# First layer's neighbour sums: edge indexing, per-window count matrices on TensorE, and a branch to the old chunked path

A Trainium2 kernel in raw Bass, reviewed for correctness before it was run.

## The reference

~~~python
import numpy as np
import jax
import jax.numpy as jnp
def _softmax(x, axis=-1):
    return jax.nn.softmax(x, axis=axis)
def _gelu(x):
    return jax.nn.gelu(x, approximate=True)
def _silu(x):
    return jax.nn.silu(x)
def _sigmoid(x):
    return jax.nn.sigmoid(x)
def _layernorm(x, axis=-1, eps=1e-05):
    m = jnp.mean(x, axis=axis, keepdims=True)
    v = jnp.var(x, axis=axis, keepdims=True)
    return (x - m) / jnp.sqrt(v + eps)
def _scatter_add(tgt, idx, src, axis=0):
    return tgt.at[idx].add(src)
def _segment_sum(src, seg, n):
    return jax.ops.segment_sum(src, seg, n)
kernel_name = 'mk_gnn_preln_d2_gnn_r8_e0a30c'
def setup_inputs(seed: int=0):
    np.random.seed(seed)
    _w = jnp.asarray
    def _rec_inputs():
        import jax
        import jax.numpy as jnp
        _gk = jax.random.key(seed)
        x = -0.0005121 + 1.001 * jax.random.normal(jax.random.fold_in(_gk, 1), (6250, 64), jnp.float32)
        _s = jax.random.randint(jax.random.fold_in(_gk, 2), (100000,), 0, 6250, jnp.int32)
        _d = jax.random.randint(jax.random.fold_in(_gk, 3), (100000,), 0, 6250, jnp.int32)
        _loop = jnp.arange(6250, dtype=jnp.int32)
        src = jnp.concatenate([_s, _d, _loop])
        dst = jnp.concatenate([_d, _s, _loop])
        _o = jnp.argsort(dst, stable=True)
        src = src[_o]
        dst = dst[_o]
        edge_attr3_2x64 = jax.random.uniform(jax.random.fold_in(_gk, 12), (206250, 2, 64), jnp.float32, 0.0, 1)
        return (x, src, dst, edge_attr3_2x64)
    x, src, dst, edge_attr3_2x64 = _rec_inputs()
    def _L0_gnn_setup():
        import jax, jax.numpy as jnp
        import numpy as np
        N_NODES = 6250
        N_EDGES = 100000
        IN_FEAT = 64
        OUT_FEAT = 64
        key = jax.random.key(seed)
        k_h, k_src, k_dst, k_w = jax.random.split(key, 4)
        h = jax.random.normal(k_h, (N_NODES, IN_FEAT), dtype=jnp.float32)
        src = jax.random.randint(k_src, (N_EDGES,), 0, N_NODES, dtype=jnp.int64)
        dst = jax.random.randint(k_dst, (N_EDGES,), 0, N_NODES, dtype=jnp.int64)
        W = jax.random.normal(k_w, (2 * IN_FEAT, OUT_FEAT), dtype=jnp.float32) * (1.0 / np.sqrt(2 * IN_FEAT))
        b = jnp.zeros((OUT_FEAT,), dtype=jnp.float32)
        return {'h': h, 'src': src, 'dst': dst, 'W': W, 'b': b}
    _L0_gnn_all = _L0_gnn_setup()
    _L0_gnn_in = {k: v for k, v in _L0_gnn_all.items() if k in ('W', 'b')}
    del _L0_gnn_all
    def _L1_gnn_setup():
        import jax, jax.numpy as jnp
        import numpy as np
        BETA = 0.2
        GAMMA = 0.95
        N_NODES = 12500
        N_EDGES = 200000
        D = 64
        key = jax.random.key(seed)
        k1, k2, k3, k4 = jax.random.split(key, 4)
        z = jax.random.normal(k1, (N_NODES, D), dtype=jnp.float32)
        e = jax.random.uniform(k2, (N_EDGES, 2, D), dtype=jnp.float32)
        src = jax.random.randint(k3, (N_EDGES,), 0, N_NODES, dtype=jnp.int64)
        dst = jax.random.randint(k4, (N_EDGES,), 0, N_NODES, dtype=jnp.int64)
        return {'z': z, 'e': e, 'src': src, 'dst': dst}
    _L1_gnn_all = _L1_gnn_setup()
    _L1_gnn_in = {k: v for k, v in _L1_gnn_all.items() if k in ()}
    del _L1_gnn_all
    return {'x': x, 'src': src, 'dst': dst, 'edge_attr3_2x64': edge_attr3_2x64, 'L0_gnn_W': _L0_gnn_in['W'], 'L0_gnn_b': _L0_gnn_in['b']}
def reference(x, src, dst, edge_attr3_2x64, L0_gnn_W, L0_gnn_b):
    import jax
    import jax.numpy as jnp
    def _L0_gnn_ref(h, src, dst, W, b):
        import jax, jax.numpy as jnp
        import numpy as np
        N_NODES = 6250
        N_EDGES = 100000
        IN_FEAT = 64
        OUT_FEAT = 64
        msgs = h[src]
        summed = jax.ops.segment_sum(msgs, dst, num_segments=N_NODES)
        deg = jax.ops.segment_sum(jnp.ones((src.shape[0],), h.dtype), dst, num_segments=N_NODES)
        h_N = summed / jnp.maximum(deg, 1.0)[:, None]
        h_total = jnp.concatenate([h, h_N], axis=1)
        return h_total @ W + b
    def _L1_gnn_ref(z, e, src, dst):
        import jax, jax.numpy as jnp
        import numpy as np
        BETA = 0.2
        GAMMA = 0.95
        N_NODES = 12500
        N_EDGES = 200000
        D = 64
        n = z.shape[0]
        zmax = jnp.max(z, axis=-1, keepdims=True)
        e0 = e[:, 0, :]
        e1 = e[:, 1, :]
        q = GAMMA * zmax[src] * e1 + e0
        sum_q = jax.ops.segment_sum(q, dst, num_segments=n)
        sum_ac = jax.ops.segment_sum(e1, dst, num_segments=n)
        z_new = BETA * z + (1.0 - BETA) * sum_q / (sum_ac + 1e-06)
        deg = jax.ops.segment_sum(jnp.ones(dst.shape, dtype=z.dtype), dst, num_segments=n)
        return jnp.where(deg[:, None] > 0, z_new, z)
    h = jnp.maximum(_layernorm(x, axis=-1), 0.0)
    x = x + _L0_gnn_ref(h, src, dst, L0_gnn_W, L0_gnn_b)
    h = jnp.maximum(_layernorm(x, axis=-1), 0.0)
    x = x + _L1_gnn_ref(h, edge_attr3_2x64, src, dst)
    return x
_drawn_inputs = setup_inputs
def setup_inputs(seed=0):
    import zlib
    import numpy as np
    out = dict(_drawn_inputs(seed))
    spreads = {'L0_gnn_b': (0.0, 0.1)}
    factors = {}
    for name, (base, spread) in spreads.items():
        noise = np.random.default_rng([zlib.crc32(name.encode()), seed]).standard_normal(out[name].shape)
        drawn = base * np.exp(spread * noise) if base else spread * noise
        out[name] = jnp.asarray(drawn.astype(out[name].dtype))
    for name, factor in factors.items():
        out[name] = (out[name] * factor).astype(out[name].dtype)
    return out
~~~

## The kernel before

This version passed the check below.

~~~python
from contextlib import ExitStack
import concourse.bass as bass
from concourse import mybir
from concourse.alu_op_type import AluOpType as ALU
ACT = mybir.ActivationFunctionType
AX = mybir.AxisListType
F32 = mybir.dt.float32
BF16 = mybir.dt.bfloat16
I32 = mybir.dt.int32
U32 = mybir.dt.uint32
P = 128
N = 6250
E = 206250
D = 64
F2 = 2 * D
T = (N + P - 1) // P
NP = T * P
TAIL = N - (T - 1) * P
H1 = D + 1
EPS = 1e-5
BETA = 0.2
GAMMA = 0.95
GC = 125
GN = E // GC
TG = 7
assert GC * GN == E and T % TG == 0
def layernorm_relu(nc, dve, act_done, dve_done, xin, hout, tmp, stat, n):
    steps = [n]
    def step(ins):
        steps[0] += 1
        ins.then_inc(dve_done, 1)
        dve.wait_ge(dve_done, steps[0])
    mean, ssq, rstd = stat[:, 0, :], stat[:, 1, :], stat[:, 3, :]
    step(nc.vector.reduce_sum(mean, xin, AX.X))
    step(nc.vector.tensor_scalar(mean, mean, 1.0 / D, None, ALU.mult))
    step(nc.vector.tensor_tensor(hout, xin, mean.unsqueeze(2).to_broadcast([P, T, D]), ALU.subtract))
    return step, ssq, rstd
def build(nc, x, src, dst, edge, W, b, out):
    ctx = ExitStack()
    with ctx:
        def sb(name, shape, dt=F32):
            return ctx.enter_context(nc.sbuf_tensor(name, shape, dt))
        def sem(name):
            return ctx.enter_context(nc.semaphore(name))
        mem = dict(
            xs=sb("xs", [P, T, D]), h=sb("h", [P, T, H1]), tmp=sb("tmp", [P, T, D]), stat=sb("stat", [P, 4, T]),
            ident=sb("ident", [P, P]), W=sb("W_sb", [P, D]), bias=sb("bias", [P, D]),
            sums=sb("sums", [P, T, F2]), z=sb("z", [P, T]), deg=sb("deg", [P, T]), eps=sb("eps", [P, 1]))
        for name, shape in (("h_dram", [NP, H1]), ("acc1_dram", [NP, H1]), ("z_dram", [NP, 1]), ("acc2_dram", [NP, F2])):
            mem[name] = nc.dram_tensor(name, shape, F32).ap()
        prepare(nc, ctx, sem, mem, x, W, b)
        general_sums(nc, ctx, sem, sb, mem, src, dst, edge, 1)
        update_nodes(nc, ctx, sem, sb, mem)
        general_sums(nc, ctx, sem, sb, mem, src, dst, edge, 2)
        write_result(nc, ctx, sem, sb, mem, out)
def prepare(nc, ctx, sem, m, x, W, b):
    tail_zero, x_in, w_in = sem("tail_zero"), sem("x_in"), sem("w_in")
    id_zero, id_done = sem("id_zero"), sem("id_done")
    xv = x[0:(T - 1) * P, :].rearrange("(t p) f -> p t f", p=P)
    ln_dve, ln_act = sem("ln1_dve"), sem("ln1_act")
    eps_set, ones_set = sem("eps_set"), sem("ones_set")
    with nc.Block() as block:
        @block.sync
        def _(sp):
            sp.dma_start(m["xs"][:, 0:T - 1, :], xv).then_inc(x_in, 16)
            sp.wait_ge(tail_zero, 1)
            sp.dma_start(m["xs"][0:TAIL, T - 1, :], x[(T - 1) * P:N, :]).then_inc(x_in, 16)
            sp.dma_start(m["W"][:], W).then_inc(w_in, 16)
            sp.dma_start(m["bias"][:], b.rearrange("(o f) -> o f", o=1).to_broadcast([P, D])).then_inc(w_in, 16)
            sp.wait_ge(w_in, 32)
        @block.gpsimd
        def _(pool):
            nc.gpsimd.memset(m["xs"][:, T - 1, :], 0.0).then_inc(tail_zero, 1)
            nc.gpsimd.memset(m["eps"][:], EPS).then_inc(eps_set, 1)
            nc.gpsimd.memset(m["h"][:, :, D:H1], 1.0).then_inc(ones_set, 1)
            nc.gpsimd.memset(m["ident"][:], 0.0).then_inc(id_zero, 1)
            pool.wait_ge(id_zero, 1)
            nc.gpsimd.affine_select(out=m["ident"][:], in_=m["ident"][:], compare_op=ALU.not_equal, fill=1.0,
                                    base=0, pattern=[[-1, P]], channel_multiplier=1).then_inc(id_done, 1)
        @block.vector
        def _(dve):
            dve.wait_ge(x_in, 32)
            normalize_dve(nc, dve, ln_dve, ln_act, m["xs"][:], m["h"][:, :, 0:D], m)
        @block.scalar
        def _(act):
            act.wait_ge(eps_set, 1)
            normalize_act(nc, act, ln_dve, ln_act, m["h"][:, :, 0:D], m)
def normalize_dve(nc, dve, ln_dve, ln_act, xin, hout, m):
    mean, ssq, std, rstd = (m["stat"][:, i, :] for i in range(4))
    nc.vector.reduce_sum(ssq, xin, AX.X).then_inc(ln_dve, 1)
    dve.wait_ge(ln_dve, 1)
    nc.vector.tensor_scalar(mean, ssq, 1.0 / D, None, ALU.mult).then_inc(ln_dve, 1)
    dve.wait_ge(ln_dve, 2)
    nc.vector.tensor_tensor(hout, xin, mean.unsqueeze(2).to_broadcast([P, T, D]), ALU.subtract).then_inc(ln_dve, 1)
    dve.wait_ge(ln_act, 1)
    nc.vector.reduce_sum(ssq, m["tmp"][:], AX.X).then_inc(ln_dve, 1)
    dve.wait_ge(ln_act, 2)
    nc.vector.reciprocal(rstd, std).then_inc(ln_dve, 1)
    dve.wait_ge(ln_dve, 5)
    nc.vector.scalar_tensor_tensor(out=hout, in0=hout, scalar=0.0, in1=rstd.unsqueeze(2).to_broadcast([P, T, D]),
                                   op0=ALU.max, op1=ALU.mult).then_inc(ln_dve, 1)
def normalize_act(nc, act, ln_dve, ln_act, hout, m):
    act.wait_ge(ln_dve, 3)
    nc.scalar.activation(m["tmp"][:], hout, ACT.Square).then_inc(ln_act, 1)
    act.wait_ge(ln_dve, 4)
    nc.scalar.activation(m["stat"][:, 2, :], m["stat"][:, 1, :], ACT.Sqrt, bias=m["eps"][:], scale=1.0 / D).then_inc(ln_act, 1)
def general_sums(nc, ctx, sem, sb, m, src, dst, edge, layer):
    R = H1 if layer == 1 else F2
    n = f"g{layer}_"
    acc = m["acc1_dram"] if layer == 1 else m["acc2_dram"]
    idx = sb(n + "idx", [GC, 2], I32)
    dstf = sb(n + "dstf", [GC, 1])
    same = sb(n + "same", [GC, GC])
    vals = sb(n + "vals", [GC, R])
    old = sb(n + "old", [GC, R])
    new = sb(n + "new", [GC, R])
    zero = sb(n + "zero", [P, R])
    zsrc = sb(n + "zsrc", [GC, 1])
    dst_row = ctx.enter_context(nc.psum_tensor(n + "dst_row", [GC, GC], F32))
    total = ctx.enter_context(nc.psum_tensor(n + "total", [GC, R], F32))
    names = ["zeroed", "table_out", "acc_zeroed", "acc_written", "idx_in", "edge_in", "rows_in", "dst_cast", "row_ready",
             "same_ready", "vals_ready", "scaled", "sum_ready", "new_ready", "sums_in",
             "gather_begun", "scatter_begun"]
    s = {k: sem(n + k) for k in names}
    srcv = src.rearrange("(c o) -> c o", o=1)
    dstv = dst.rearrange("(c o) -> c o", o=1)
    edgev = edge.rearrange("e a f -> e (a f)")
    per_chunk_loads = 32
    rows_per_chunk = 32
    with nc.Block() as block:
        @block.sync
        def _(sp):
            if layer == 1:
                sp.dma_start(m["h_dram"].rearrange("(t p) f -> p t f", p=P), m["h"][:]).then_inc(s["table_out"], 16)
            else:
                sp.dma_start(m["z_dram"].rearrange("(t p) o -> p t o", p=P), m["z"][:].unsqueeze(2), allow_slow_non_contiguous=True).then_inc(s["table_out"], 16)
            sp.wait_ge(s["zeroed"], 1)
            sp.dma_start(acc.rearrange("(t p) f -> p t f", p=P), zero[:].unsqueeze(1).to_broadcast([P, T, R])).then_inc(s["acc_zeroed"], 16)
            sp.wait_ge(s["acc_zeroed"], 16)
            sp.wait_ge(s["table_out"], 16)
            def load(i):
                sp.dma_start(idx[:, 0:1], srcv[bass.ds(i * GC, GC), :]).then_inc(s["idx_in"], 16)
                sp.dma_start(idx[:, 1:2], dstv[bass.ds(i * GC, GC), :]).then_inc(s["idx_in"], 16)
                if layer == 2:
                    sp.dma_start(vals[:], edgev[bass.ds(i * GC, GC), :]).then_inc(s["edge_in"], 16)
            load(0)
            with sp.Fori(1, GN) as i:
                sp.wait_ge(s["acc_written"], 16 * i)
                load(i)
            sp.wait_ge(s["acc_written"], 16 * GN)
            out = m["sums"][:, :, 0:R]
            sp.dma_start(out, acc.rearrange("(t p) f -> p t f", p=P)).then_inc(s["sums_in"], 16)
            sp.wait_ge(s["sums_in"], 16)
        @block.gpsimd
        def _(pool):
            nc.gpsimd.memset(zero[:], 0.0).then_inc(s["zeroed"], 1)
            with pool.Fori(0, GN) as i:
                pool.wait_ge(s["idx_in"], 32 * i + 32)
                pool.sem_inc(s["gather_begun"], 1)
                if layer == 1:
                    pool.indirect_dma_start(vals[:], None, m["h_dram"], bass.IndirectOffsetOnAxis(idx[:, 0:1].bitcast(U32), 0)).then_inc(s["rows_in"], 16)
                else:
                    pool.indirect_dma_start(zsrc[:], None, m["z_dram"], bass.IndirectOffsetOnAxis(idx[:, 0:1].bitcast(U32), 0)).then_inc(s["rows_in"], 16)
                pool.indirect_dma_start(old[:], None, acc, bass.IndirectOffsetOnAxis(idx[:, 1:2].bitcast(U32), 0)).then_inc(s["rows_in"], 16)
                pool.wait_ge(s["new_ready"], i + 1)
                pool.sem_inc(s["scatter_begun"], 1)
                pool.indirect_dma_start(acc, bass.IndirectOffsetOnAxis(idx[:, 1:2].bitcast(U32), 0), new[:], None).then_inc(s["acc_written"], 16)
        @block.vector
        def _(dve):
            with dve.Fori(0, GN) as i:
                dve.wait_ge(s["idx_in"], 32 * i + 32)
                nc.vector.tensor_copy(dstf[:], idx[:, 1:2]).then_inc(s["dst_cast"], 1)
                dve.wait_ge(s["row_ready"], i + 1)
                nc.vector.tensor_scalar(same[:], dst_row[:], dstf[:], None, ALU.is_equal).then_inc(s["same_ready"], 1)
                dve.wait_ge(s["rows_in"], 32 * i + 32)
                if layer == 2:
                    dve.wait_ge(s["edge_in"], 16 * i + 16)
                    nc.vector.scalar_tensor_tensor(out=vals[:, 0:D], in0=vals[:, D:F2], scalar=zsrc[:], in1=vals[:, 0:D],
                                                   op0=ALU.mult, op1=ALU.add).then_inc(s["vals_ready"], 1)
                dve.wait_ge(s["sum_ready"], i + 1)
                nc.vector.tensor_tensor(new[:], total[:], old[:], ALU.add).then_inc(s["new_ready"], 1)
        @block.tensor
        def _(pe):
            with pe.Fori(0, GN) as i:
                pe.wait_ge(s["dst_cast"], i + 1)
                nc.tensor.matmul(dst_row[:], dstf[:].to_broadcast([GC, GC]), m["ident"][0:GC, 0:GC], start=True, stop=True).then_inc(s["row_ready"], 1)
                pe.wait_ge(s["same_ready"], i + 1)
                if layer == 1:
                    pe.wait_ge(s["rows_in"], 32 * i + 32)
                else:
                    pe.wait_ge(s["vals_ready"], i + 1)
                nc.tensor.matmul(total[:], same[:], vals[:], start=True, stop=True).then_inc(s["sum_ready"], 1)
def update_nodes(nc, ctx, sem, sb, m):
    cat = sb("cat", [P, TG, F2])
    catT = sb("catT", [P, TG, P])
    rdeg = sb("rdeg", [P, T])
    psT = ctx.enter_context(nc.psum_tensor("psT", [P, 8, P], F32))
    psY = ctx.enter_context(nc.psum_tensor("psY", [P, 8, D], F32))
    deg_done, rdeg_done, bias_added, h_copied, n_scaled = (sem(k) for k in ("deg_done", "rdeg_done", "bias_added", "h_copied", "n_scaled"))
    turned, turned_out, projected, x_updated = (sem(k) for k in ("turned", "turned_out", "projected", "x_updated"))
    ln_dve, ln_act, z_max = sem("ln2_dve"), sem("ln2_act"), sem("z_max")
    with nc.Block() as block:
        @block.vector
        def _(dve):
            nc.vector.tensor_copy(m["deg"][:].unsqueeze(2), m["sums"][:, :, D:H1]).then_inc(deg_done, 1)
            dve.wait_ge(deg_done, 1)
            nc.vector.tensor_scalar(rdeg[:], m["deg"][:], 1.0, None, ALU.max).then_inc(rdeg_done, 1)
            dve.wait_ge(rdeg_done, 1)
            nc.vector.reciprocal(rdeg[:], rdeg[:]).then_inc(rdeg_done, 1)
            nc.vector.tensor_tensor(m["xs"][:], m["xs"][:], m["bias"][:].unsqueeze(1).to_broadcast([P, T, D]), ALU.add).then_inc(bias_added, 1)
            dve.wait_ge(rdeg_done, 2)
            nc.vector.tensor_tensor(m["sums"][:, :, 0:D], m["sums"][:, :, 0:D], rdeg[:].unsqueeze(2).to_broadcast([P, T, D]), ALU.mult).then_inc(n_scaled, 1)
            dve.wait_ge(bias_added, 1)
            dve.wait_ge(n_scaled, 1)
            with dve.Fori(0, T // TG) as g:
                nc.vector.tensor_copy(cat[:, :, 0:D], m["h"][:, bass.ds(g * TG, TG), 0:D]).then_inc(h_copied, 1)
                nc.vector.tensor_copy(cat[:, :, D:F2], m["sums"][:, bass.ds(g * TG, TG), 0:D]).then_inc(h_copied, 1)
                dve.wait_ge(projected, g + 1)
                xg = m["xs"][:, bass.ds(g * TG, TG), :]
                nc.vector.tensor_tensor(xg, xg, psY[:, 0:TG, :], ALU.add).then_inc(x_updated, 1)
            dve.wait_ge(x_updated, T // TG)
            normalize_dve(nc, dve, ln_dve, ln_act, m["xs"][:], m["h"][:, :, 0:D], m)
            dve.wait_ge(ln_dve, 6)
            nc.vector.tensor_reduce(m["z"][:], m["h"][:, :, 0:D], AX.X, ALU.max).then_inc(z_max, 1)
            dve.wait_ge(z_max, 1)
            nc.vector.tensor_scalar(m["z"][:], m["z"][:], GAMMA, None, ALU.mult).then_inc(z_max, 1)
        @block.tensor
        def _(pe):
            with pe.Fori(0, T // TG) as g:
                pe.wait_ge(h_copied, 2 * g + 2)
                for k in range(TG):
                    last = nc.tensor.transpose(psT[:, k, :], cat[:, k, :], m["ident"][:])
                last.then_inc(turned, 1)
                pe.wait_ge(turned_out, g + 1)
                for k in range(TG):
                    last = nc.tensor.matmul(psY[:, k, :], catT[:, k, :], m["W"][:], start=True, stop=True)
                last.then_inc(projected, 1)
        @block.scalar
        def _(act):
            with act.Fori(0, T // TG) as g:
                act.wait_ge(turned, g + 1)
                nc.scalar.copy(catT[:], psT[:, 0:TG, :]).then_inc(turned_out, 1)
            normalize_act(nc, act, ln_dve, ln_act, m["h"][:, :, 0:D], m)
def write_result(nc, ctx, sem, sb, m, out):
    coef = sb("coef", [P, T])
    den, coef_done, ratio, summed, stored = (sem(k) for k in ("den", "coef_done", "ratio", "summed", "stored"))
    q, ac = m["sums"][:, :, 0:D], m["sums"][:, :, D:F2]
    h = m["h"][:, :, 0:D]
    with nc.Block() as block:
        @block.vector
        def _(dve):
            nc.vector.tensor_scalar(ac, ac, 1e-6, None, ALU.add).then_inc(den, 1)
            nc.vector.tensor_scalar(coef[:], m["deg"][:], 0.0, BETA, ALU.is_equal, ALU.max).then_inc(coef_done, 1)
            dve.wait_ge(den, 1)
            nc.vector.reciprocal(ac, ac).then_inc(den, 1)
            dve.wait_ge(coef_done, 1)
            nc.vector.tensor_tensor(h, h, coef[:].unsqueeze(2).to_broadcast([P, T, D]), ALU.mult).then_inc(coef_done, 1)
            dve.wait_ge(den, 2)
            nc.vector.scalar_tensor_tensor(out=q, in0=q, scalar=1.0 - BETA, in1=ac, op0=ALU.mult, op1=ALU.mult).then_inc(ratio, 1)
            dve.wait_ge(coef_done, 2)
            nc.vector.tensor_tensor(h, h, m["xs"][:], ALU.add).then_inc(coef_done, 1)
            dve.wait_ge(ratio, 1)
            dve.wait_ge(coef_done, 3)
            nc.vector.tensor_tensor(m["tmp"][:], h, q, ALU.add).then_inc(summed, 1)
        @block.sync
        def _(sp):
            sp.wait_ge(summed, 1)
            sp.dma_start(out[0:(T - 1) * P, :].rearrange("(t p) f -> p t f", p=P), m["tmp"][:, 0:T - 1, :]).then_inc(stored, 16)
            sp.dma_start(out[(T - 1) * P:N, :], m["tmp"][0:TAIL, T - 1, :]).then_inc(stored, 16)
            sp.wait_ge(stored, 32)
_INS = ['x', 'src', 'dst', 'edge_attr3_2x64', 'L0_gnn_W', 'L0_gnn_b']
def kernel(**inputs):
    import numpy as _np
    import concourse.bacc as _bacc
    from concourse import mybir as _mybir
    from concourse.bass_utils import run_bass_kernel_spmd as _run
    nc = _bacc.Bacc("TRN2", target_bir_lowering=False, num_devices=1)
    arrays, args = {}, []
    for name in _INS:
        a = _np.ascontiguousarray(inputs[name])
        arrays[f"in_{name}_dram"] = a
        args.append(nc.dram_tensor(f"in_{name}_dram", a.shape, _mybir.dt.from_np(a.dtype), kind="ExternalInput").ap())
    out = nc.dram_tensor("out_0_dram", (N, D), F32, kind="ExternalOutput").ap()
    build(nc, *args, out)
    r = _run(nc, [arrays], core_ids=[0])
    return r.results[0]["out_0_dram"]
~~~

## The change

The first layer's 1650 serial gather, add and scatter chunks are replaced by dense work. A new stage packs each sorted edge into a key and finds where each window of 8 destination nodes starts. It also tests whether the edges are sorted and every window fits in 384 of them. For regular graphs the kernel then builds one-hot matrices per window and multiplies them into source-by-destination counts. Those counts times the normalized features, already in SBUF, give the sums and degrees; irregular graphs take the old path.

~~~diff
--- before.py
+++ after.py
@@ -23,19 +23,28 @@
 GC = 125
 GN = E // GC
 TG = 7
 assert GC * GN == E and T % TG == 0
-def layernorm_relu(nc, dve, act_done, dve_done, xin, hout, tmp, stat, n):
-    steps = [n]
-    def step(ins):
-        steps[0] += 1
-        ins.then_inc(dve_done, 1)
-        dve.wait_ge(dve_done, steps[0])
-    mean, ssq, rstd = stat[:, 0, :], stat[:, 1, :], stat[:, 3, :]
-    step(nc.vector.reduce_sum(mean, xin, AX.X))
-    step(nc.vector.tensor_scalar(mean, mean, 1.0 / D, None, ALU.mult))
-    step(nc.vector.tensor_tensor(hout, xin, mean.unsqueeze(2).to_broadcast([P, T, D]), ALU.subtract))
-    return step, ssq, rstd
+WD = 8
+WT = P // WD
+WN = T * WT
+WV = 3
+WE = WV * P
+KW = T * WD
+KS = 512
+WS = 4
+OS = 2
+BS = 4
+WNP = 7 * P
+AR, AC = 110, 1875
+LR = 375
+LN = E // LR
+assert AR * AC == E and LN * LR == E and AC % LR == 0 and KW < KS and WN < WNP
+SK = 8
+SE = SK * P
+SN = (E + SE - 1) // SE
+SW = 64
+SO = SN * SE - E
 def build(nc, x, src, dst, edge, W, b, out):
     ctx = ExitStack()
     with ctx:
         def sb(name, shape, dt=F32):
@@ -47,10 +56,20 @@
             ident=sb("ident", [P, P]), W=sb("W_sb", [P, D]), bias=sb("bias", [P, D]),
             sums=sb("sums", [P, T, F2]), z=sb("z", [P, T]), deg=sb("deg", [P, T]), eps=sb("eps", [P, 1]))
         for name, shape in (("h_dram", [NP, H1]), ("acc1_dram", [NP, H1]), ("z_dram", [NP, 1]), ("acc2_dram", [NP, F2])):
             mem[name] = nc.dram_tensor(name, shape, F32).ap()
+        m = mem
+        m["key_dram"] = nc.dram_tensor("key_dram", [E, 2], F32).ap()
+        m["start_dram"] = nc.dram_tensor("start_dram", [WNP], F32).ap()
+        m["starts"] = sb("starts", [1, WNP], I32)
+        m["irregular"] = sb("irregular", [1, 1], I32)
         prepare(nc, ctx, sem, mem, x, W, b)
-        general_sums(nc, ctx, sem, sb, mem, src, dst, edge, 1)
+        index_edges(nc, sem, mem, src, dst)
+        irregular = nc.values_load(m["irregular"][0:1, 0:1], min_val=0, max_val=4 * P)
+        with nc.If(irregular > 0):
+            general_sums(nc, ctx, sem, sb, mem, src, dst, edge, 1)
+        with nc.Else():
+            window_sums(nc, sem, mem)
         update_nodes(nc, ctx, sem, sb, mem)
         general_sums(nc, ctx, sem, sb, mem, src, dst, edge, 2)
         write_result(nc, ctx, sem, sb, mem, out)
 def prepare(nc, ctx, sem, m, x, W, b):
@@ -189,8 +208,224 @@
                     pe.wait_ge(s["rows_in"], 32 * i + 32)
                 else:
                     pe.wait_ge(s["vals_ready"], i + 1)
                 nc.tensor.matmul(total[:], same[:], vals[:], start=True, stop=True).then_inc(s["sum_ready"], 1)
+def index_edges(nc, sem, m, src, dst):
+    ctx = ExitStack()
+    with ctx:
+        def sb(name, shape, dt=F32):
+            return ctx.enter_context(nc.sbuf_tensor(name, shape, dt))
+        srca, dsta = sb("srca", [AR, AC], I32), sb("dsta", [AR, AC], I32)
+        hi8, wid, low, part = (sb(k, [AR, AC], I32) for k in ("hi8", "wid", "low", "part"))
+        pairs = sb("pairs", [AR, AC, 2])
+        follow = sb("follow", [AR, 1], I32)
+        diff = sb("diff", [AR, AC])
+        bad = sb("bad", [P, 4])
+        badsum = sb("badsum", [P, 1])
+        ones = sb("ones_col", [P, 1])
+        lastrow = sb("lastrow", [AR, AC // LR])
+        w8 = sb("w8", [P, 7])
+        w8i = sb("w8i", [P, 7], I32)
+        junk = sb("junk", [P, LN])
+        row = sb("row", [P, 7])
+        rowi = sb("rowi", [P, 7], I32)
+        looked = sb("looked", [P, 7, LR], I32)
+        lookedf = sb("lookedf", [P, 7, LR])
+        within = sb("within", [P, 7])
+        start = sb("start", [P, 7])
+        srow = sb("srow", [1, WNP])
+        sdiff = sb("sdiff", [1, WNP])
+        ps_last = ctx.enter_context(nc.psum_tensor("ps_last", [P, 8, P], F32))
+        ps_bad = ctx.enter_context(nc.psum_tensor("ps_bad", [1, 1], F32))
+        idx_in, follow_in, key_out, start_out, start_in, row_in = (sem(k) for k in ("a_idx_in", "a_follow_in", "a_key_out", "a_start_out", "a_start_in", "a_row_in"))
+        memsets, w8_made, dve, act, last_spread, bad_total, ident_used = (sem(k) for k in ("a_memsets", "a_w8_made", "a_dve", "a_act", "a_last_spread", "a_bad_total", "a_ident"))
+        RC = AC // LR
+        with nc.Block() as block:
+            @block.sync
+            def _(sp):
+                sp.dma_start(dsta[:], dst.rearrange("(p c) -> p c", c=AC)).then_inc(idx_in, 16)
+                sp.wait_ge(memsets, 1)
+                sp.dma_start(follow[0:AR - 1, :], dst.rearrange("(p c) -> p c", c=AC)[1:AR, 0:1]).then_inc(follow_in, 16)
+                sp.dma_start(srca[:], src.rearrange("(p c) -> p c", c=AC)).then_inc(idx_in, 16)
+                sp.wait_ge(act, 2)
+                sp.dma_start(m["key_dram"].rearrange("(p c) a -> p (c a)", c=AC), pairs[:].rearrange("p c a -> p (c a)")).then_inc(key_out, 16)
+                sp.wait_ge(key_out, 16)
+            @block.gpsimd
+            def _(pool):
+                nc.gpsimd.memset(follow[:], 1 << 20).then_inc(memsets, 1)
+                nc.gpsimd.memset(ones[:], 1.0).then_inc(memsets, 1)
+                nc.gpsimd.memset(bad[:], 0.0).then_inc(memsets, 1)
+                nc.gpsimd.iota(w8i[:], [[P * WD, 7]], base=0, channel_multiplier=WD).then_inc(w8_made, 1)
+                pool.wait_ge(dve, 5)
+                for c in range(7):
+                    pool.indirect_dma_start(looked[:, c, :], None, dst.rearrange("(r c) -> r c", c=LR), bass.IndirectOffsetOnAxis(rowi[:, c:c + 1].bitcast(U32), 0)).then_inc(row_in, 16)
+                pool.wait_ge(row_in, 112)
+            @block.vector
+            def _(v):
+                v.wait_ge(idx_in, 16)
+                nc.vector.tensor_copy(lastrow[:], dsta[:].rearrange("p (r c) -> p r c", c=LR)[:, :, LR - 1]).then_inc(dve, 1)
+                v.wait_ge(w8_made, 1)
+                nc.vector.tensor_copy(w8[:], w8i[:]).then_inc(dve, 1)
+                v.wait_ge(dve, 2)
+                v.wait_ge(last_spread, 1)
+                for c in range(7):
+                    last = nc.vector.tensor_scalar(junk[:, 0:RC * AR].rearrange("p (r c) -> p r c", c=AR), ps_last[:, 0:RC, 0:AR], w8[:, c:c + 1], None, ALU.is_lt, ALU.add, accum_out=row[:, c:c + 1])
+                    if c == 6:
+                        last.then_inc(dve, 1)
+                v.wait_ge(dve, 3)
+                nc.vector.tensor_scalar(row[:], row[:], float(LN - 1), None, ALU.min).then_inc(dve, 1)
+                v.wait_ge(dve, 4)
+                nc.vector.tensor_copy(rowi[:], row[:]).then_inc(dve, 1)
+                v.wait_ge(idx_in, 32)
+                nc.vector.tensor_scalar(wid[:], dsta[:], 3, 9, ALU.logical_shift_right, ALU.logical_shift_left).then_inc(dve, 1)
+                nc.vector.tensor_scalar(hi8[:], srca[:], 7, 3, ALU.logical_shift_right, ALU.logical_shift_left).then_inc(dve, 1)
+                nc.vector.tensor_scalar(low[:], srca[:], P - 1, None, ALU.bitwise_and).then_inc(dve, 1)
+                v.wait_ge(dve, 6)
+                nc.vector.scalar_tensor_tensor(out=part[:], in0=dsta[:], scalar=WD - 1, in1=wid[:], op0=ALU.bitwise_and, op1=ALU.bitwise_or).then_inc(dve, 1)
+                v.wait_ge(dve, 9)
+                nc.vector.tensor_tensor(part[:], part[:], hi8[:], ALU.bitwise_or).then_inc(dve, 1)
+                nc.vector.tensor_tensor(diff[:, 0:AC - 1], dsta[:, 1:AC], dsta[:, 0:AC - 1], ALU.subtract).then_inc(dve, 1)
+                v.wait_ge(follow_in, 16)
+                nc.vector.tensor_tensor(diff[:, AC - 1:AC], follow[:], dsta[:, AC - 1:AC], ALU.subtract).then_inc(dve, 1)
+                v.wait_ge(dve, 12)
+                nc.vector.tensor_reduce(badsum[0:AR, :], diff[:], AX.X, ALU.min).then_inc(dve, 1)
+                v.wait_ge(dve, 13)
+                v.wait_ge(memsets, 3)
+                nc.vector.tensor_scalar(bad[0:AR, 0:1], badsum[0:AR, :], 0.0, None, ALU.is_lt).then_inc(dve, 1)
+                v.wait_ge(row_in, 112)
+                nc.vector.tensor_copy(lookedf[:], looked[:]).then_inc(dve, 1)
+                v.wait_ge(dve, 15)
+                for c in range(7):
+                    last = nc.vector.tensor_scalar(junk[:, 0:LR], lookedf[:, c, :], w8[:, c:c + 1], None, ALU.is_lt, ALU.add, accum_out=within[:, c:c + 1])
+                    if c == 6:
+                        last.then_inc(dve, 1)
+                v.wait_ge(dve, 16)
+                nc.vector.scalar_tensor_tensor(out=start[:], in0=row[:], scalar=float(LR), in1=within[:], op0=ALU.mult, op1=ALU.add).then_inc(dve, 1)
+                v.wait_ge(start_in, 16)
+                nc.vector.tensor_tensor(sdiff[:, 0:WN], srow[:, 1:WN + 1], srow[:, 0:WN], ALU.subtract).then_inc(dve, 1)
+                v.wait_ge(dve, 18)
+                nc.vector.tensor_reduce(sdiff[:, WN:WN + 1], sdiff[:, 0:WN], AX.X, ALU.max).then_inc(dve, 1)
+                v.wait_ge(dve, 19)
+                nc.vector.tensor_scalar(bad[0:1, 1:2], sdiff[:, WN:WN + 1], float(WE), None, ALU.is_gt).then_inc(dve, 1)
+                nc.vector.tensor_scalar(m["starts"][:], srow[:], float(E - WE), None, ALU.min).then_inc(dve, 1)
+                v.wait_ge(dve, 20)
+                nc.vector.reduce_sum(badsum[:], bad[:], AX.X).then_inc(dve, 1)
+                v.wait_ge(bad_total, 1)
+                nc.vector.tensor_copy(m["irregular"][:], ps_bad[:]).then_inc(dve, 1)
+            @block.tensor
+            def _(pe):
+                pe.wait_ge(dve, 1)
+                for r in range(RC):
+                    last = nc.tensor.matmul(ps_last[:, r, 0:AR], lastrow[:, r:r + 1].to_broadcast([AR, P]), m["ident"][0:AR, 0:AR], start=True, stop=True)
+                last.then_inc(last_spread, 1)
+                pe.wait_ge(dve, 22)
+                nc.tensor.matmul(ps_bad[:], badsum[:], ones[:], start=True, stop=True).then_inc(bad_total, 1)
+            @block.scalar
+            def _(a):
+                a.wait_ge(dve, 8)
+                nc.scalar.copy(pairs[:, :, 1], low[:]).then_inc(act, 1)
+                a.wait_ge(dve, 10)
+                nc.scalar.copy(pairs[:, :, 0], part[:]).then_inc(act, 1)
+                a.wait_ge(dve, 17)
+                a.dma_start(m["start_dram"].rearrange("(c p) -> p c", p=P), start[:], allow_slow_non_contiguous=True).then_inc(start_out, 16)
+                a.wait_ge(start_out, 16)
+                a.dma_start(srow[:], m["start_dram"].rearrange("(o c) -> o c", o=1)).then_inc(start_in, 16)
+def window_sums(nc, sem, m):
+    ctx = ExitStack()
+    with ctx:
+        def sb(name, shape, dt=F32):
+            return ctx.enter_context(nc.sbuf_tensor(name, shape, dt))
+        FP16 = mybir.dt.float16
+        iota_i = sb("iota_i", [P, KW], I32)
+        iota = sb("iota", [P, KW], FP16)
+        keys = sb("keys", [P, WS, WV, 2])
+        base = sb("base", [P, WT])
+        base_i = sb("base_i", [P, WT], I32)
+        hot_src = sb("hot_src", [P, OS, WV, P], BF16)
+        hot_key = sb("hot_key", [P, OS, WV, KW], BF16)
+        counts = sb("counts", [P, 2, T, P])
+        ps_counts = [ctx.enter_context(nc.psum_tensor(f"ps_counts{k}", [P, 512], F32)) for k in range(BS)]
+        ps_sums = [ctx.enter_context(nc.psum_tensor(f"ps_sums{k}", [P, 512], F32)) for k in range(2)]
+        iotas, iota_cast, base_set = sem("w_iotas"), sem("w_iota_cast"), sem("w_base_set")
+        keys_in = [sem(f"w_keys_in{k}") for k in range(WS)]
+        hots_made, counted, counts_out, summed, sums_out = (sem(k) for k in ("w_hots_made", "w_counted", "w_counts_out", "w_summed", "w_sums_out"))
+        with nc.Block() as block:
+            @block.sync
+            def _(sp):
+                sp.sem_inc(hots_made, WS)
+                with sp.Fori(0, WN, WS) as g:
+                    _, starts = nc.values_load_multi_w_load_instructions(
+                        m["starts"][0:1, bass.ds(g, WS)], engines=[mybir.EngineType.SP], min_val=0, max_val=E - WE,
+                        skip_runtime_bounds_check_because="the starts are clamped to this range when they are computed")
+                    for k in range(WS):
+                        sp.wait_ge(hots_made, g + k + 1)
+                        sp.dma_start(keys[:, k, :, :].rearrange("p j a -> p (j a)"),
+                                     m["key_dram"][bass.ds(starts[k], WE), :].rearrange("(p j) a -> p (j a)", j=WV)).then_inc(keys_in[k], 16)
+            @block.gpsimd
+            def _(pool):
+                nc.gpsimd.iota(iota_i[:], [[1, KW]], base=0, channel_multiplier=0).then_inc(iotas, 1)
+                nc.gpsimd.iota(base_i[:], [[KS, WT]], base=0, channel_multiplier=0).then_inc(iotas, 1)
+            @block.vector
+            def _(dve):
+                dve.sem_inc(counted, OS)
+                dve.wait_ge(iotas, 2)
+                nc.vector.tensor_copy(iota[:], iota_i[:]).then_inc(iota_cast, 1)
+                nc.vector.tensor_copy(base[:], base_i[:]).then_inc(base_set, 1)
+                dve.wait_ge(iota_cast, 1)
+                with dve.Fori(0, T) as t:
+                    dve.wait_ge(base_set, t + 1)
+                    for i in range(WT):
+                        k = i % WS
+                        dve.wait_ge(keys_in[k], t * (WT // WS * 16) + (i // WS + 1) * 16)
+                        dve.wait_ge(counted, t * WT + (i + 1))
+                        for j in range(WV):
+                            nc.vector.tensor_scalar(hot_src[:, i % OS, j, :], iota[:, 0:P], keys[:, k, j, 1:2], None, ALU.is_equal)
+                            last = nc.vector.tensor_scalar(hot_key[:, i % OS, j, :], iota[:], base[:, i:i + 1], keys[:, k, j, 0:1], ALU.add, ALU.is_equal)
+                        last.then_inc(hots_made, 1)
+                    dve.wait_ge(hots_made, t * WT + (WT + WS))
+                    nc.vector.tensor_scalar(base[:], base[:], float(WT * KS), None, ALU.add).then_inc(base_set, 1)
+            @block.tensor
+            def _(pe):
+                pe.sem_inc(counts_out, BS)
+                pe.sem_inc(sums_out, 2)
+                def product(t, half):
+                    pe.wait_ge(counts_out, t * WT + (WT + BS))
+                    pe.wait_ge(sums_out, t + 1)
+                    for c in range(T):
+                        last = nc.tensor.matmul(ps_sums[half][:, 0:H1], counts[:, half, c, :], m["h"][:, c, :], start=(c == 0), stop=(c == T - 1))
+                    last.then_inc(summed, 1)
+                def count(t, half, first=False):
+                    for i in range(WT):
+                        pe.wait_ge(hots_made, t * WT + (i + 1 + WS))
+                        pe.wait_ge(counts_out, t * WT + (i + 1))
+                        for j in range(WV):
+                            last = nc.tensor.matmul(ps_counts[i % BS][:, 0:KW], hot_src[:, i % OS, j, :], hot_key[:, i % OS, j, :], start=(j == 0), stop=(j == WV - 1))
+                        last.then_inc(counted, 1)
+                        if i == 1 and not first:
+                            product(t - 1, 1 - half)
+                count(0, 0, first=True)
+                with pe.Fori(1, T, 2) as t:
+                    count(t, 1)
+                    count(t + 1, 0)
+                product(T - 1, 0)
+            @block.scalar
+            def _(act):
+                act.sem_inc(summed, 2)
+                def sums_to_sbuf(t, half):
+                    act.wait_ge(summed, t + 3)
+                    nc.scalar.copy(m["sums"][:, bass.ds(t, 1), 0:H1], ps_sums[half][:, 0:H1].unsqueeze(1)).then_inc(sums_out, 1)
+                def counts_to_sbuf(t, half, first=False):
+                    act.wait_ge(summed, t + 1)
+                    for i in range(WT):
+                        act.wait_ge(counted, t * WT + (i + 1 + OS))
+                        nc.scalar.copy(counts[:, half, :, i * WD:(i + 1) * WD], ps_counts[i % BS][:, 0:KW].rearrange("p (c d) -> p c d", d=WD)).then_inc(counts_out, 1)
+                        if i == 1 and not first:
+                            sums_to_sbuf(t - 1, 1 - half)
+                counts_to_sbuf(0, 0, first=True)
+                with act.Fori(1, T, 2) as t:
+                    counts_to_sbuf(t, 1)
+                    counts_to_sbuf(t + 1, 0)
+                sums_to_sbuf(T - 1, 0)
 def update_nodes(nc, ctx, sem, sb, m):
     cat = sb("cat", [P, TG, F2])
     catT = sb("catT", [P, TG, P])
     rdeg = sb("rdeg", [P, T])
~~~

## The check

The check is the build for the chip, then a run in the instruction-level simulator with its race detector on. The run must end, and the outputs must be finite and agree with the reference within bounds. The ways it can end:

A. it passes
B. a data race: two accesses to the same memory (SBUF, PSUM or DRAM) that nothing orders, a PSUM bank conflict among them
C. a semaphore race: a wait that different increments can meet, or an increment or clear that is not ordered with a wait and can change what the wait sees
D. deadlock or hang: instructions wait on each other for ever, whether the build finds the cycle, the simulator stops, or the run times out
E. NaN or inf turns up in an output or on the way
F. wrong values: finite, but they differ from the reference by more than the check allows
G. a read of memory that was never written or still holds another tile's data, or an access out of bounds
H. the build refuses the kernel: no space, an operand or instruction that the hardware rules do not allow, or a check of the builder such as low-precision accumulation
I. the chip stops the program with an error

## The review, before the run

**Index stage, loads.** SP issues `dsta` with `.then_inc(idx_in, 16)`, waits only for `memsets`, issues the `follow` load, then issues `srca` with `.then_inc(idx_in, 16)`. Nothing on SP waits for `dsta` to land, so both loads can be in flight on one semaphore.

VectorE starts with `v.wait_ge(idx_in, 16)` and reads `dsta` into `lastrow`. A count of 16 can be all of `dsta`, all of `srca`, or a mixture. The Trainium skill's "DMA: Bandwidth & Descriptors" says a DMA's increments arrive per engine as each finishes. It adds that two in-flight DMAs sharing a semaphore make a partial wait meaningless, and that one queue gives no completion order.

Every other multi-DMA wait takes the whole outstanding total: `x_in` 32, `row_in` 112, chunk `idx_in` 32 per trip. The window stage gives each key slot its own `keys_in[k]`. The later `v.wait_ge(idx_in, 32)` is sound but comes after the `lastrow` read. This place deserves the least trust. Simulated values may well be right, but an ordering check has reason to object.

**Index stage, the rest.**
- The `dve` increments count to 23. The cross-engine waits match: Pool at 5 (`rowi`), ACT at 8, 10 and 17, PE at 1 and 22. One in-order engine makes them all.
- `follow` is memset before its DMA. `ones` and `bad` are covered by `memsets` 3 and then `dve` 22. `start_dram` is read only after `start_out` 16.
- The seven writes to `junk` in each counting loop have no wait between them. They are write-after-write on one engine and nobody reads them, but the check may still object to them.
- The `follow` load strides DRAM by 1875 elements without `allow_slow_non_contiguous`. Its last dimension has size 1, so a refusal is possible but unlikely.

**Index arithmetic.** The key is `(dst>>3)*512 + (src>>7)*8 + (dst&7)`. Its low part is at most 391, below `KW` = 392, and the whole stays below 2^24, so it is exact in fp32. `start = row*375 + within`, with `row` clamped to 549, gives E past the end. A window averages 264 edges with a spread near 16, so 384 suffices and the regular branch runs. Clamping starts to E−384 still covers the last windows, and foreign edges fail the key match.

**Window stage, with w = 16t+i.**
- `keys`: SP needs `hots_made` ≥ w+1. With credit 4 that means window w−4 is consumed. DVE waits for 16·(w//4+1) on the slot's own semaphore.
- `hot_src`/`hot_key`: `counted` ≥ w+1 with credit 2 frees the slot of w−2.
- `ps_counts`: `counts_out` ≥ w+1 with credit 4 frees the bank of w−4.
- `counts` halves: ACT waits `summed` ≥ t+1, so product t−2 is done. `product` waits for all 16 copies.
- `ps_sums`: `sums_out` ≥ t+1 frees the bank of t−2.
- Each credit `sem_inc` precedes the other engine's increments through a data chain, so these waits are unambiguous. PE and ACT both handle tile t−1's sums after i=1, so no cycle forms. The paired loop covers t=1..48.
- `base` is updated only after `hots_made` reaches 16t+20, and the next trip waits on `base_set`.

**Space.** The index stage peaks near 167 KB per partition. PSUM needs two banks for the old path plus six for the window stage, exactly eight.

**Numerics and layout.** fp16 `iota` is exact to 391 and bf16 one-hots are exact. `counts` and `h` are fp32. Destination t·128+8i+d lands on the right row of `sums`, and the ones column gives the degree. Tail rows get zero counts.

**Branch.** Each arm holds one Block, and the preceding Block separates `irregular` from its load. The exact builder behaviour of `nc.If`/`nc.Else` and `accum_out` is a residual risk.

Chances: A 16%, B 15%, C 54%, D 3%, E 1%, F 3%, G 2%, H 5%, I 1%.

Forecast: C

## The result

The version was refused by the build.

~~~text
ValueError: Your last dimension for in_dst_dram ap.ap=[[1875, 109]] isn't contiguous! This results in O(n) DMAs for 1 element each. Fix or silence with `dma_start(..., allow_slow_non_contiguous=True)` or `with nc.allow_non_contiguous_dma(reason=...)`, which add [1, 1] padding
  line 519, in kernel: build(nc, *args, out)
  line 66, in build: index_edges(nc, sem, mem, src, dst)
  line 243, in index_edges: @block.sync
  line 247, in _: sp.dma_start(follow[0:AR - 1, :], dst.rearrange("(p c) -> p c", c=AC)[1:AR, 0:1]).then_inc(follow_in, 16)
~~~

## The repair

A later version passed the same check. Against the failing version:

~~~diff
--- before.py
+++ after.py
@@ -225,7 +225,7 @@
         lastrow = sb("lastrow", [AR, AC // LR])
         w8 = sb("w8", [P, 7])
         w8i = sb("w8i", [P, 7], I32)
-        junk = sb("junk", [P, LN])
+        junk = sb("junk", [P, 7, LN], BF16)
         row = sb("row", [P, 7])
         rowi = sb("rowi", [P, 7], I32)
         looked = sb("looked", [P, 7, LR], I32)
@@ -236,7 +236,7 @@
         sdiff = sb("sdiff", [1, WNP])
         ps_last = ctx.enter_context(nc.psum_tensor("ps_last", [P, 8, P], F32))
         ps_bad = ctx.enter_context(nc.psum_tensor("ps_bad", [1, 1], F32))
-        idx_in, follow_in, key_out, start_out, start_in, row_in = (sem(k) for k in ("a_idx_in", "a_follow_in", "a_key_out", "a_start_out", "a_start_in", "a_row_in"))
+        idx_in, src_in, follow_in, key_out, start_out, start_in, row_in = (sem(k) for k in ("a_idx_in", "a_src_in", "a_follow_in", "a_key_out", "a_start_out", "a_start_in", "a_row_in"))
         memsets, w8_made, dve, act, last_spread, bad_total, ident_used = (sem(k) for k in ("a_memsets", "a_w8_made", "a_dve", "a_act", "a_last_spread", "a_bad_total", "a_ident"))
         RC = AC // LR
         with nc.Block() as block:
@@ -244,8 +244,8 @@
             def _(sp):
                 sp.dma_start(dsta[:], dst.rearrange("(p c) -> p c", c=AC)).then_inc(idx_in, 16)
                 sp.wait_ge(memsets, 1)
-                sp.dma_start(follow[0:AR - 1, :], dst.rearrange("(p c) -> p c", c=AC)[1:AR, 0:1]).then_inc(follow_in, 16)
-                sp.dma_start(srca[:], src.rearrange("(p c) -> p c", c=AC)).then_inc(idx_in, 16)
+                sp.dma_start(follow[0:AR - 1, :], dst.rearrange("(p c) -> p c", c=AC)[1:AR, 0:1], allow_slow_non_contiguous=True).then_inc(follow_in, 16)
+                sp.dma_start(srca[:], src.rearrange("(p c) -> p c", c=AC)).then_inc(src_in, 16)
                 sp.wait_ge(act, 2)
                 sp.dma_start(m["key_dram"].rearrange("(p c) a -> p (c a)", c=AC), pairs[:].rearrange("p c a -> p (c a)")).then_inc(key_out, 16)
                 sp.wait_ge(key_out, 16)
@@ -268,14 +268,14 @@
                 v.wait_ge(dve, 2)
                 v.wait_ge(last_spread, 1)
                 for c in range(7):
-                    last = nc.vector.tensor_scalar(junk[:, 0:RC * AR].rearrange("p (r c) -> p r c", c=AR), ps_last[:, 0:RC, 0:AR], w8[:, c:c + 1], None, ALU.is_lt, ALU.add, accum_out=row[:, c:c + 1])
+                    last = nc.vector.tensor_scalar(junk[:, c, 0:RC * AR].rearrange("p (r c) -> p r c", c=AR), ps_last[:, 0:RC, 0:AR], w8[:, c:c + 1], None, ALU.is_lt, ALU.add, accum_out=row[:, c:c + 1])
                     if c == 6:
                         last.then_inc(dve, 1)
                 v.wait_ge(dve, 3)
                 nc.vector.tensor_scalar(row[:], row[:], float(LN - 1), None, ALU.min).then_inc(dve, 1)
                 v.wait_ge(dve, 4)
                 nc.vector.tensor_copy(rowi[:], row[:]).then_inc(dve, 1)
-                v.wait_ge(idx_in, 32)
+                v.wait_ge(src_in, 16)
                 nc.vector.tensor_scalar(wid[:], dsta[:], 3, 9, ALU.logical_shift_right, ALU.logical_shift_left).then_inc(dve, 1)
                 nc.vector.tensor_scalar(hi8[:], srca[:], 7, 3, ALU.logical_shift_right, ALU.logical_shift_left).then_inc(dve, 1)
                 nc.vector.tensor_scalar(low[:], srca[:], P - 1, None, ALU.bitwise_and).then_inc(dve, 1)
@@ -295,7 +295,7 @@
                 nc.vector.tensor_copy(lookedf[:], looked[:]).then_inc(dve, 1)
                 v.wait_ge(dve, 15)
                 for c in range(7):
-                    last = nc.vector.tensor_scalar(junk[:, 0:LR], lookedf[:, c, :], w8[:, c:c + 1], None, ALU.is_lt, ALU.add, accum_out=within[:, c:c + 1])
+                    last = nc.vector.tensor_scalar(junk[:, c, 0:LR], lookedf[:, c, :], w8[:, c:c + 1], None, ALU.is_lt, ALU.add, accum_out=within[:, c:c + 1])
                     if c == 6:
                         last.then_inc(dve, 1)
                 v.wait_ge(dve, 16)
~~~

## Which parts matter

Each of these was run through the same check:

- the repair without its part at lines 228 to 228 (from `junk = sb("junk", [P, LN])`) of the failing version: was refused by the build ("IndexError: too many indices for AP: access pattern is 2-dimensional, but 3 were indexed /   line 519, in kernel: build(nc, *args, out) /   line 66, in build: index_edges(nc, sem, mem, src, dst)")
- the repair without its part at lines 271 to 271 (from `last = nc.vector.tensor_scalar(junk[:, 0:RC * AR].rearrange("p (r c) -`) of the failing version: was refused by the build ("IndexError: slice (Some(0), Some(550), None) for dimension 1 is out of range [0, 7] for [128, 7, 550] /   line 519, in kernel: build(nc, *args, out) /   line 66, in build: index_edges(nc, sem, mem, src, dst)")
- the repair without its part at lines 278 to 278 (from `v.wait_ge(idx_in, 32)`) of the failing version: deadlocked ("DeadlockException: Deadlock detected! / simulate(): machine quiescent with 19 timeline(s) still parked — deadlock: /   core 0 I-112: parked on SemWait { wait: SyncWait { sync_type: semaphore, id: 119, ant_name: Some("a_act"), wait_mode: sem_ge_imm, wait_value: Some(2), wait_reg: None }, receive_overhead_ns: 0 }")
- the repair without its part at lines 298 to 298 (from `last = nc.vector.tensor_scalar(junk[:, 0:LR], lookedf[:, c, :], w8[:, `) of the failing version: was refused by the build ("IndexError: slice (Some(0), Some(375), None) for dimension 1 is out of range [0, 7] for [128, 7, 550] /   line 519, in kernel: build(nc, *args, out) /   line 66, in build: index_edges(nc, sem, mem, src, dst)")
- only the part of the repair at lines 228 to 228 (from `junk = sb("junk", [P, LN])`) of the failing version: was refused by the build, as before
- only the part of the repair at lines 239 to 239 (from `idx_in, follow_in, key_out, start_out, start_in, row_in = (sem(k) for `) of the failing version: was refused by the build, as before

## Why

The build stopped at this line of the sync block in `index_edges`:

`sp.dma_start(follow[0:AR - 1, :], dst.rearrange("(p c) -> p c", c=AC)[1:AR, 0:1]).then_inc(follow_in, 16)`

**How the message comes about.** `dst` is flat in DRAM. The rearrange with `c=AC` gives rows of 1875 elements, and `[1:AR, 0:1]` takes the first element of rows 1 to 109. That is 109 elements, each 1875 after the one before. The column dimension has count 1, and the access pattern that the tool prints no longer has it: `ap.ap=[[1875, 109]]`, where 1875 is `AC` and 109 is `AR - 1`. The last dimension left is therefore the row step, which is not 1. The builder objects with "isn't contiguous! This results in O(n) DMAs for 1 element each" unless the call says that this is intended.

The refusal comes while the sync block is being built. Nothing was simulated, so the race detector never saw this version.

**What removes it.** The repair adds `allow_slow_non_contiguous=True` to that `dma_start`. The message offers this remedy and says that it adds `[1, 1]` padding. The same 109 elements are loaded. The flag accepts a slow transfer and changes no data, so it answers a cost check; no wrong result is being hidden. No run shows the flag alone. Its role rests on the traceback, which names this line, and on the passing version, which carries the flag.

**The other lines.** The rest of the repair does two separate things.

- It splits `srca` onto its own semaphore `src_in`, and VectorE then waits `v.wait_ge(src_in, 16)`.
- It widens `junk` to `[P, 7, LN]` in BF16, so that the seven trips of each counting loop write separate slices.

Neither touches the refused call. Applying only the new `junk` line, or only the new semaphore line, was "refused by the build, as before".

Leaving out other single parts fails for reasons internal to the repair. Without the wide `junk`, three-index uses meet a two-dimensional tile. Without either of the changed uses, a slice up to 550 or 375 meets a dimension of 7.

Without the changed wait, the run deadlocks. In code order, SP's `sp.wait_ge(act, 2)` stands first and VectorE's `v.wait_ge(idx_in, 32)` later. `idx_in` now receives 16 only, from `dsta`. VectorE stops with `dve` at 5, ACT's `a.wait_ge(dve, 8)` is never met, and SP stays parked. The tool line printed names only the `a_act` wait; the rest is counted from the code.

**Not settled.** No run shows whether the failing version with only the flag would then pass. The shared `idx_in` and the reused `junk` may each have been a second fault that the build refusal hid, or may have been accepted by the check.

## On a chip

The objection is the builder's: by the skill pages this load should bring the right 109 elements on a chip, slowly, though nothing was run there. The Trainium skill's "DMA: Bandwidth & Descriptors" says a strided last dimension becomes one descriptor per element, and about 109 is far below its limit of 65,535 per engine.

## The review in hindsight

The review found the exact call and the missing flag, then let it go: "Its last dimension has size 1, so a refusal is possible but unlikely." It treated a trailing dimension of count 1 as probably contiguous and cited no evidence for that. The printed pattern `[[1875, 109]]` shows that dimension gone and the stride of 1875 exposed.

The kernel before the change already held the evidence. Its store to `z_dram` uses `rearrange("(t p) o -> p t o", p=P)`, where `o` has size 1, and it passes `allow_slow_non_contiguous=True`. Dropping `o` there leaves a last step of 128. The chunk loads from `srcv` also end in a size-1 dimension and need no flag, but dropping it leaves a step of 1. In the new code the `start_dram` store in the scalar block carries the flag, and the `follow` load is the strided one without it.

The forecast went to C for the shared `idx_in`. The repair does split that semaphore, and the cited DMA rule supports the concern for a chip. No run shows the simulator objecting to it, and a build refusal comes before any race can be reported.

## What to carry to other kernels

When a change adds a DMA that picks one column out of a row-major DRAM view, strike out the dimensions of count 1 and look at the step of the last one left. If that step is not 1, expect the builder, in a raw Bass kernel like this one, to refuse the call unless it is told that the slow pattern is intended. Search the same kernel for calls that already carry such a flag and compare their shapes. Close suspicions about the build before weighing races, because a refused build never reaches the race detector.
